# A change to a kernel

A Trainium2 kernel in raw Bass. Each change is traced through the code before it is run; then its result is given, and at the end why.

## The inputs

From the reference program:

~~~python
kernel_name = 'mk_hybrid_d1_jaxref_r4_e774d6'
~~~

The reference program's inputs, by name, type and shape:

~~~text
L0_attn_a_x: float32 [8, 2048, 256]
L0_attn_a_in_proj_w: float32 [512, 256]
L0_attn_a_sel_proj_w: float32 [2072, 256]
L0_attn_a_out_proj_w: float32 [256, 512]
L0_attn_a_A_log: float32 [8]
L0_attn_a_dt_bias: float32 [8]
L0_attn_a_rms_weight: float32 [512]
L0_attn_b_in_w: float32 [256, 768]
L0_attn_b_in_b: float32 [768]
L0_attn_b_short_w: float32 [768, 3]
L0_attn_b_short_b: float32 [768]
L0_attn_b_mlp_w1: float32 [3, 64]
L0_attn_b_mlp_b1: float32 [64]
L0_attn_b_mlp_w2: float32 [64, 64]
L0_attn_b_mlp_b2: float32 [64]
L0_attn_b_mlp_w3: float32 [64, 64]
L0_attn_b_mlp_b3: float32 [64]
L0_attn_b_mlp_wo: float32 [64, 256]
L0_attn_b_freq: float32 [1, 64]
L0_attn_b_filt_bias: float32 [256]
L0_attn_b_out_w: float32 [256, 256]
L0_attn_b_out_b: float32 [256]
L0_ffn_W_r: float32 [256, 256]
L0_ffn_W_k: float32 [256, 256]
L0_ffn_W_v: float32 [256, 256]
L0_ffn_mu_r: float32 [256]
L0_ffn_mu_k: float32 [256]
~~~

## The kernel

This version passes the check below. Parts that the changes do not touch are left out, as marked.

~~~python
import numpy as np
import concourse.bass as bass
from concourse import mybir
from collections import namedtuple
from contextlib import ExitStack
F32 = mybir.dt.float32
F32R = mybir.dt.float32r
ALU = mybir.AluOpType
ACT = mybir.ActivationFunctionType
BATCH, SEQ, DIM = 8, 2048, 256
HEADS, HEAD_U, STATE = 8, 64, 128
TOK = 128
CHUNKS = SEQ // TOK
TILES = BATCH * CHUNKS
COLS = TILES * HEADS
KT = DIM // 128
GROUP = 4
# ... lines 18 to 25 stand in the diff
TWO_PI_LO = float(2.0 * np.pi - 6.28125)
SIN_LIMIT = 3.1415925
def wait(eng, sem, value):
    if isinstance(value, int) and value <= 0:
        return
    eng.wait_ge(sem, value)
def over(ap, n):
    return ap.unsqueeze(len(ap.shape)).broadcast_to(list(ap.shape) + [n])
def normalise_tokens(nc, ctx, t):
    sb = lambda name, shape, dt=F32: ctx.enter_context(nc.sbuf_tensor(name, shape, dt))
    ps = lambda name, shape, dt=F32: ctx.enter_context(nc.psum_tensor(name, shape, dt))
    sem = lambda name: ctx.enter_context(nc.semaphore(name))
    w_scal = sb("w_scal", [128, KT, 32])
    R, GROUPS, LAGS, PEELED = 4, TILES // 4, 4, 2
    xg = [sb(f"xg{u}", [128, 4, DIM]) for u in range(R)]
    two = lambda name, shape: [sb(f"{name}{p}", shape) for p in range(2)]
# ... lines 42 to 66 left out
    with nc.Block() as block:
        @block.sync
        def _(sp):
            sp.wait_ge(consts, 1)
            sp.dma_start(w_scal[:, :, 0:24], t["w_scal"].rearrange("(k p) n -> p k n", p=128)).then_inc(w_in, 16)
# ... lines 72 to 99 left out
            g_.tensor_tensor(t["bound"][:, :], t["upto"][:, :], t["ident"][:, :], ALU.subtract)
            pool.drain()
            g_.tensor_scalar(t["bound"][:, :], t["bound"][:, :], BEYOND, None, ALU.mult)
            pool.drain()
            g_.tensor_tensor(t["bound"][:, :], t["bound"][:, :], t["ident"][:, :], ALU.add)
# ... lines 105 to 141 left out
        def _(pe):
# ... lines 143 to 162 left out
            def scalars_over(n, g, v):
# ... lines 164 to 166 left out
                nc.tensor.transpose(p_sc[p][:, :, :].rearrange("p q n -> p (q n)"), scT[p][:, :], t["ident"][:, :]).then_inc(scal_ready, 1)
# ... lines 168 to 173 left out
        def _(act):
# ... lines 175 to 185 left out
            def take_rows(n, g, v):
# ... lines 187 to 189 left out
                nc.scalar.copy(scT[p][:, :], p_scT[p][:, :]).then_inc(rows_taken, 1)
# ... lines 191 to 194 left out
            for p in range(2):
                act.wait_ge(xt_out[p], 16 * GROUPS // 2)
def scan_and_filter(nc, ctx, t):
    sb = lambda name, shape, dt=F32: ctx.enter_context(nc.sbuf_tensor(name, shape, dt))
    sem = lambda name: ctx.enter_context(nc.semaphore(name))
    HALF = SEQ // 2
    params = sb("params_all", [128, TILES, P_ALL])
# ... lines 202 to 208 stand in the diff
    params_flat = params[:, :, :].rearrange("p t n -> p (t n)")
    pos = params_flat[0:3, 0:SEQ]
    w1, w2, w3, wo = sb("mlp_w1", [3, FILT]), sb("mlp_w2", [128, FILT]), sb("mlp_w3", [128, FILT]), sb("mlp_wo", [128, DIM])
    freq_b = sb("freq_b", [128, 4])
    h, r, m = sb("mlp_h", [128, HALF]), sb("mlp_r", [128, HALF]), sb("mlp_m", [128, HALF])
    taps = sb("taps", [128, KT, TOK - 1 + SEQ])
# ... lines 215 to 217 left out
    pp = [ctx.enter_context(nc.psum_tensor(f"p_sp{k}", [128, COLS], F32)) for k in range(3)]
    ph = ctx.enter_context(nc.psum_tensor("p_mlp", [128, HALF], F32))
    names = "small_in weights_in weights_hi weights_done scan_dve scan_act scan_pe layer_out reduced sine taps_out stored".split()
    DT, LOGS, OMD, ANGLES, TURNED, PARAMS = range(1, 7)
    SOFT, EL, EXPS, SINES = range(1, 5)
    CUMULATED, SUMS, ROWS = range(1, 4)
    s = {n: sem("sf_" + n) for n in names}
    as3 = lambda ap: ap.rearrange("p (t h) -> p t h", h=HEADS)
    col = lambda at: params[:, :, at:at + HEADS]
    w_u, w_bc, in_w = t["w_u_sb"], t["w_bc_sb"], t["in_w_sb"]
    LAYERS = ((w1, pos), (w2, h), (w3, h))
    outs = ((ph, 0, 0), (pp[0], 0, 1), (pp[1], 1, 0), (pp[2], 1, 1))
    with nc.Block() as block:
        @block.sync
        def _(sp):
            by_k = lambda name: t[name].rearrange("(k p) n -> p k n", p=128)
            sp.dma_start(dt_bias[:, :], t["dt_bias"].partition_broadcast(128)).then_inc(s["small_in"], 16)
            sp.dma_start(a_neg[:, :], t["A_log"].partition_broadcast(128)).then_inc(s["small_in"], 16)
            sp.dma_start(pos, t["pos"]).then_inc(s["small_in"], 16)
            sp.dma_start(w1[:, :], t["mlp_w1"]).then_inc(s["small_in"], 16)
            for half in range(2):
                rows = slice(half * FILT, (half + 1) * FILT)
                for dst, src in ((w2, "mlp_w2"), (w3, "mlp_w3"), (wo, "mlp_wo"), (freq_b, "freq_b")):
                    sp.dma_start(dst[rows, :], t[src]).then_inc(s["small_in"], 16)
            for dst, src in ((raw_bc, by_k("w_bc")), (raw_u, by_k("w_u")), (raw_in, by_k("in_w")),
# ... lines 243 to 245 left out
                sp.dma_start(dst, src).then_inc(s["weights_in"], 16)
            sp.wait_ge(s["weights_done"], 1)
            for k in range(KT):
                sp.dma_start(taps[:, k, TOK - 1:], t["decay"][k * 128:(k + 1) * 128, :]).then_inc(s["weights_in"], 16)
# ... lines 250 to 259 stand in the diff
            w_out, rms_w, mu, mu_rest = t["w_out_sb"], t["rms_w_sb"], t["mu_sb"], t["mu_rest_sb"]
# ... lines 261 to 267 stand in the diff
            for k in range(4):
                g_.tensor_scalar(w_out[:, k, :], w_out[:, k, :], rms_w[:, k:k + 1], None, ALU.mult)
# ... lines 270 to 277 left out
            for n, (raw, (hi, lo)) in enumerate(((raw_bc, w_bc), (raw_u, w_u), (raw_in, in_w))):
                pool.wait_ge(s["weights_hi"], n + 1)
                for k in range(KT):
# ... lines 281 to 286 stand in the diff
            v_ = nc.vector
            scal = t["scal"]
# ... lines 289 to 309 left out
            v_.scalar_tensor_tensor(out=arr["m"][:, :], in0=arr["dt"][:, :], scalar=-1.0, in1=arr["dt"][:, :],
                                    op0=ALU.mult, op1=ALU.max).then_inc(s["scan_dve"], 1)
            reduce_layer(0)
            dve.wait_ge(s["scan_act"], SOFT)
# ... lines 314 to 318 left out
            v_.reciprocal(arr["m2"][:, :], arr["e2"][:, :])
            v_.tensor_tensor(as3(arr["dth"][:, :]), as3(arr["dt"][:, :]), scal[:, :, 16:24], ALU.mult)
            v_.tensor_tensor(as3(arr["a"][:, :]), as3(arr["dt"][:, :]),
                             a_neg[:, :].unsqueeze(1).broadcast_to([128, TILES, HEADS]), ALU.mult)
# ... lines 323 to 329 stand in the diff
            reduce_layer(1)
            dve.wait_ge(s["scan_pe"], CUMULATED)
            off4 = off.rearrange("p (b c h) -> p b c h", b=BATCH, c=CHUNKS)
# ... lines 333 to 341 left out
            dve.drain().then_inc(s["scan_dve"], 1)
            for shift, dst in ((0.0, turn), (0.25, arr["m"][:, :])):
# ... lines 344 to 354 left out
                if shift:
                    v_.tensor_scalar(dst, dst, 2.0 * np.pi * shift, None, ALU.add)
                    dve.drain()
                v_.tensor_scalar(dst, dst, SIN_LIMIT, -SIN_LIMIT, ALU.min, ALU.max)
# ... lines 359 to 366 stand in the diff
            v_.reciprocal(arr["e1"][:, :], arr["e2"][:, :])
            dve.drain()
            v_.scalar_tensor_tensor(out=col(P_RHO), in0=as3(arr["gam"][:, :]), scalar=TINY, in1=as3(arr["e1"][:, :]), op0=ALU.max, op1=ALU.mult)
            dve.wait_ge(s["scan_act"], SINES)
            pair = params[:, :, P_SIN:P_SIN + 16].rearrange("p t (h s) -> p t h s", s=2)
            v_.tensor_copy(col(P_COS), as3(arr["dt"][:, :]))
# ... lines 373 to 378 stand in the diff
            dve.drain().then_inc(s["scan_dve"], 1)
            reduce_layer(2)
# ... lines 381 to 387 left out
        def _(act):
            s_ = nc.scalar
            act.wait_ge(s["scan_dve"], DT)
# ... lines 391 to 396 left out
            act.drain().then_inc(s["scan_act"], 1)
            act.wait_ge(s["reduced"], 1)
            s_.activation(h[:, :], r[:, :], ACT.Sin).then_inc(s["sine"], 1)
            act.wait_ge(s["weights_in"], 16 * 11)
            for raw, (hi, lo) in ((raw_bc, w_bc), (raw_u, w_u), (raw_in, in_w)):
                s_.copy(hi[:, :, :], raw).then_inc(s["weights_hi"], 1)
            act.wait_ge(s["reduced"], 2)
# ... lines 404 to 416 stand in the diff
            s_.activation(arr["dt"][:, :], arr["m"][:, :], ACT.Sin)
            act.drain().then_inc(s["scan_act"], 1)
            act.wait_ge(s["reduced"], 3)
            s_.activation(h[:, :], r[:, :], ACT.Sin).then_inc(s["sine"], 1)
        @block.tensor
        def _(pe):
            mm = nc.tensor.matmul
            def filter_layer(layer):
                w, src = LAYERS[layer]
# ... lines 426 to 438 left out
            pe.wait_ge(s["scan_dve"], LOGS)
# ... lines 440 to 443 left out
            pe.wait_ge(s["scan_dve"], OMD)
# ... lines 445 to 450 left out
            pe.wait_ge(s["scan_dve"], ANGLES)
            for q in range(2):
                c = slice(q * 512, (q + 1) * 512)
                mm(pp[0][:, c], t["upto"][:, :], arr["a"][:, c], start=True, stop=True)
                mm(pp[1][:, c], t["after"][:, :], arr["a"][:, c], start=True, stop=True)
# ... lines 456 to 463 stand in the diff
            for bank, k, half in outs:
                rows = slice(half * FILT, (half + 1) * FILT)
                for q in range(2):
                    c = slice(q * 512, (q + 1) * 512)
                    last = mm(bank[:, c], wo[rows, k * 128:(k + 1) * 128], h[rows, c], start=True, stop=True)
                last.then_inc(s["layer_out"], 1)
def mixer_and_first_ffn(nc, ctx, t):
# ... lines 471 to 481 stand in the diff
    two = lambda name, shape, dt=F32: [sb(f"{name}{p}", shape, dt) for p in range(2)]
    xnT_raw = two("xnT_raw", [128, KT, TOK])
    xnT = [two(f"xnT{p}", [128, KT, TOK], F32R) for p in range(2)]
    par = two("par", [128, QUAD, P_ALL])
# ... lines 486 to 492 stand in the diff
    y_sq, half_sum, y_sum, ms_eps, y_rstd = sb("y_sq", [128, 512]), sb("half_sum", [128, 256]), sb("y_sum", [128, 128]), sb("ms_eps", [128, 1]), sb("y_rstd", [128, 1])
    x = two("x_quad", [128, QUAD, DIM])
    xn = {n: sb(f"xn_{n}", [128, QUAD, DIM]) for n in (1, 2)}
# ... lines 496 to 499 left out
    k_sq, gate = sb("k_sq", [128, KT, SPAN]), sb("gate", [128, QUAD, DIM])
    x2T = two("x2T", [128, KT, SPAN], F32R)
    conv, vx = sb("conv", [128, 6, SPAN]), sb("vx", [128, KT, SPAN])
    up_last, up_kept, up_before, halo, halo_more = (sb(n, [128, 6, 2]) for n in ("up_last", "up_kept", "up_before", "halo", "halo_more"))
# ... lines 504 to 515 stand in the diff
                               "residual2", "rstd2", "norm2", "x2n_over", "x2_hi", "x2_lo", "load_xnT0", "load_xnT1", "load_el0", "load_el1"), 2)
    PER_QUAD |= dict.fromkeys(BY_GROUP, 2 * QUAD)
    PER_QUAD |= dict.fromkeys(("widen", "took", "taps"), 6)
    def wait_for(eng, step, i):
        if step[:-1] in BY_GROUP:
            step, i = step[:-1], 2 * i + int(step[-1])
        each = 16 if step.startswith(("load", "store")) else 1
        wait(eng, s[step], min(i + 1, PER_QUAD.get(step, QUAD) * QUADS) * each if isinstance(i, int) else (i + 1) * each)
    def wait_loaded(eng, what, w):
        wait(eng, s[f"{what}{w.p}"], 16 * ((w.n - w.p) // 2 + 1) if isinstance(w.n, int) else 8 * (w.n + (2 - w.p)))
# ... lines 526 to 536 left out
    def bank_read(eng, uses, key, n):
        at = [name for name, _, _, _ in uses].index(key)
        if isinstance(n, int):
            for m, (_, reader, each, off) in enumerate(uses):
                wait_for(eng, reader, each * (n - (0 if m < at else 1)) + off)
        else:
            _, reader, each, off = uses[at - 1]
            wait_for(eng, reader, each * n + (off - (0 if at else each)))
    BC = "bc"
    heads = lambda ap: ap.rearrange("p (h n) -> p h n", h=GROUP)
# ... lines 547 to 549 left out
    of_group = lambda at, w, g: par[w.p][:, w.q, at + g * GROUP:at + (g + 1) * GROUP]
# ... lines 551 to 554 left out
            def tile(q, lag, step, *args):
                i = QUAD * n + q - lag
                if 0 <= i < TILES:
                    step(i, Place(i // QUAD, i % QUAD, i // QUAD % 2), *args)
            def quad(lag, step, *args):
                if 0 <= n - lag < QUADS:
                    step(n - lag, (n - lag) % 2, *args)
            body(tile, quad, n)
    with nc.Block() as block:
        @block.sync
        def _(sp):
            at = lambda n: n if isinstance(n, int) else sp.snap(n)
# ... lines 567 to 578 left out
            def load_el(i, w):
                rows_at, freed = at(i * (HEADS * TOK)), at(2 * i - 2)
                wait(sp, s["take_y"], freed)
                src = el_rows[bass.ds(rows_at, HEADS * TOK)]
# ... lines 583 to 585 left out
            def load_par(n, pp):
                par_at, freed = at(n * (QUAD * P_ALL)), at(n * QUAD - QUAD)
                taken = at(n * (2 * QUAD) - 2 * QUAD)
                wait(sp, s["carry_state"], freed)
# ... lines 590 to 595 stand in the diff
                wait(sp, s["store_x2"], stored)
                sp.dma_start(x[pp][:, :, :], rows("x", block_at)).then_inc(s[f"load_x{pp}"], 16)
# ... lines 598 to 601 left out
            def store_conv(n, pp):
                tok_at, done = at(n * SPAN), at(n * 1)
                wait_for(sp, "short_filter", done)
                sp.dma_start(flat["x0T_dram"][:, :, bass.ds(tok_at, SPAN)], conv[:, 0:KT, :]).then_inc(s["store_x0"], 16)
# ... lines 606 to 618 stand in the diff
                        quad(2, store_conv)
            rounds(body)
# ... lines 621 to 623 left out
        def _(pe):
            mm, tp = nc.tensor.matmul, nc.tensor.transpose
            pe.wait_ge(s["setup"], 1)
            def project_bc(i, w, g, c):
                wait_for(pe, "split_rest", i)
                wait_for(pe, f"rotate_{BC[c]}{1 - g}", i - 1 + g)
                for n, (p, q, k) in enumerate(SPLIT):
                    last = mm(p_bc[c][:, :], xnT[w.q % 2][p][:, k, :], w_bc[q][:, k, c * 1024 + g * W4:c * 1024 + (g + 1) * W4],
# ... lines 632 to 641 stand in the diff
                for n, (p, q, k) in enumerate(SPLIT):
                    last = mm(p_gram[:, :], xnT[w.q % 2][p][:, k, :], w_u[q][:, k, :], start=(n == 0), stop=(n == len(SPLIT) - 1))
# ... lines 644 to 650 left out
            def gram(i, w, g):
                wait_for(pe, f"copy_b{g}", i)
                wait_for(pe, f"copy_c{g}", i)
# ... lines 654 to 657 left out
                last.then_inc(s["gram"], 1)
            def outputs(i, w, g):
                wait_for(pe, f"mix{g}", i)
# ... lines 661 to 673 left out
                last.then_inc(s["outputs"], 1)
# ... lines 675 to 689 left out
            def sum_over(j, w, n, q):
                wait_for(pe, "pair_sums", j)
                bank_read(pe, BANK_POST[Y_BANK[q]], f"sum_over{q}", n)
                mm(p_post[Y_BANK[q]][:, 0:1], y_sum[:, :], t["ones"][:, 0:1], start=True, stop=True).then_inc(s["sum_over"], 1)
# ... lines 694 to 727 left out
            def x2n_over(n, pp):
# ... lines 729 to 734 left out
            def widen(n, pp, e):
# ... lines 736 to 792 left out
        def _(act):
            s_ = nc.scalar
            def split_xnT(i, w):
# ... lines 796 to 798 left out
                s_.copy(xnT[w.q % 2][0][:, :, :], xnT_raw[w.q % 2][:, :, :]).then_inc(s["split_hi"], 1)
            def exponentials(i, w, g):
                wait_for(act, f"logs{g}", i)
                wait_for(act, f"mix{g}", i - 1)
                s_.activation(decay[g][:, :], p_arg[:, :], ACT.Exp).then_inc(s["exp"], 1)
            def own_bounds(i, w, g):
                wait_loaded(act, "load_par", w)
                wait_for(act, f"own{g}", i - 1)
# ... lines 807 to 809 left out
                last.then_inc(s["diagonal"], 1)
            def copy_turned(i, w, g, c):
                wait_for(act, f"over_{BC[c]}{g}", i)
                wait_for(act, f"gram{g}", i - 1)
                if c == 1:
                    wait_for(act, f"outputs{g}", i - 1)
                s_.copy(turned_t[g][c][:, :], p_tr[:, :]).then_inc(s[f"copy_{BC[c]}"], 1)
            def copy_state(i, w):
                wait_for(act, "turn_state", i)
                wait_for(act, "outputs1", i - 1)
                s_.copy(state[1 - w.q % 2][:, :], p_tr[:, :]).then_inc(s["copy_state"], 1)
            def square_y(j, w):
                wait_for(act, "take_y1", j)
                wait_for(act, "pair_sums", j - 1)
                s_.activation(y_sq[:, :], yT[w.q % 2][:, :], ACT.Square, scale=float((HEADS * HEAD_U) ** -0.5)).then_inc(s["square_y"], 1)
            def mean_square(j, w, q):
                wait_for(act, "sum_over", j)
                wait_for(act, "scan_rstd", j - 1)
                s_.activation(ms_eps[:, :], p_post[Y_BANK[q]][:, 0:1], ACT.Identity, bias=rms_eps[:, :]).then_inc(s["mean_sq"], 1)
            def normalised(n, pp, which, half):
                wait_for(act, f"rstd{which}", 2 * n + half)
                wait_for(act, "xn_over" if which == 1 else "x2n_over", 2 * (n - 1) + 1)
                for q in (2 * half, 2 * half + 1):
                    last = s_.activation(xn[which][:, q, :], x[pp][:, q, :], ACT.Identity, scale=rstd[which][:, q:q + 1], bias=shift[which][:, q:q + 1])
                last.then_inc(s[f"norm{which}"], 1)
# ... lines 835 to 843 left out
            def relu_squared(n, pp, e):
                wait_for(act, "key", 2 * n + e)
                wait_for(act, "value", 2 * (n - 1) + 1)
                s_.activation(k_sq[:, e, :], p_post[e][:, :], ACT.Relu).then_inc(s["relu"], 1)
                act.drain()
                s_.activation(k_sq[:, e, :], k_sq[:, e, :], ACT.Square).then_inc(s["key_sq"], 1)
            def tanh(n, pp, h):
                wait_for(act, "receptance", 2 * n + h)
                wait_for(act, "residual2", 2 * (n - 1) + h)
                s_.activation(gate[:, 2 * h:2 * h + 2, :], p_post[1 - h][:, :].rearrange("p (q c) -> p q c", q=2), ACT.Tanh, scale=0.5).then_inc(s["tanh"], 1)
            def x2_hi(n, pp, k):
                wait_for(act, "x2n_over", 2 * n + k)
                wait_for(act, "widen", 6 * (n - 1) + 5)
                s_.copy(x2T[0][:, k, :], p_post[k][:, :]).then_inc(s["x2_hi"], 1)
            def take_up(n, pp, e):
                wait_for(act, "widen", 6 * n + e)
                wait_for(act, "halo", n)
                wait_for(act, "short_filter", n - 1)
                if e < KT:
                    wait_for(act, "store_x0", n - 1)
                column = p_post[W_BANK[e]]
# ... lines 865 to 870 stand in the diff
                    tile(q, 1, exponentials, 1)
                    if q == 1:
                        quad(2, x2_hi, 0)
# ... lines 874 to 914 left out
        def _(pool):
            g_ = nc.gpsimd
            for p in range(2):
                g_.memset(state[p][:, :], 0.0)
                g_.memset(state_p[p][:, :], 0.0)
# ... lines 920 to 937 stand in the diff
                if c == 0:
                    wait_for(pool, "new_state", i - 2)
                g_.tensor_tensor(turned(w, g, c)[:, :], rot1[c][:, :], rot2[c][:, :], ALU.add).then_inc(s[f"turn_{BC[c]}"], 1)
            def decay_values(i, w):
                wait_for(pool, "gate_values", i)
                wait_for(pool, "new_state", i - 1)
                g_.tensor_tensor(all_heads(u_w[:, :]), all_heads(u_g[:, :]), over(param(P_W, w), HEAD_U), ALU.mult).then_inc(s["weigh_values"], 1)
# ... lines 945 to 959 left out
            def layer_rstd(n, pp, which, half):
                wait_for(pool, f"residual{which}", 4 * n + 2 * half + 1 if which == 1 else 2 * n + half)
                wait_for(pool, f"norm{which}", 2 * (n - 1) + half)
# ... lines 963 to 966 left out
                g_.tensor_tensor(shift[which][:, c], minus_mean[which][:, c], rstd[which][:, c], ALU.mult).then_inc(s[f"rstd{which}"], 1)
# ... lines 968 to 975 left out
            def before_filter(n, pp):
                wait_for(pool, "took", 6 * (n - 1) + 5)
                wait_for(pool, "short_filter", n - 1)
# ... lines 979 to 986 left out
                g_.tensor_tensor(halo[:, :, 0], halo[:, :, 0], halo_more[:, :, 0], ALU.add).then_inc(s["halo"], 1)
            split_xnT(0, Place(0, 0, 0))
            def body(tile, quad, n):
# ... lines 990 to 1002 stand in the diff
                    tile(q, 0, add_turned, 1, 0)
                    if q == 0:
# ... lines 1005 to 1013 left out
        def _(dve):
            v_ = nc.vector
            def rotate(i, w, g, c):
# ... lines 1017 to 1019 left out
                wait_loaded(dve, "load_par", w)
# ... lines 1021 to 1023 left out
                v_.tensor_tensor(parts(rot2[c][:, :]), parts(p_bc[c][:, :])[:, :, ::-1, :],
                                 over(sin.rearrange("p (h s) -> p h s", s=2), STATE // 2), ALU.mult).then_inc(s[f"rotate_{BC[c]}"], 1)
            def gate_values(i, w):
# ... lines 1027 to 1029 left out
                v_.tensor_tensor(all_heads(u_g[:, :]), all_heads(p_gram[:, :]), over(param(P_G, w), HEAD_U), ALU.mult).then_inc(s["gate_values"], 1)
            def cut_decay(i, w, g):
                wait_for(dve, f"diagonal{g}", i)
                wait_for(dve, f"exp{g}", i)
                v_.tensor_tensor(decay[g][:, :], decay[g][:, :], own[g][:, :], ALU.min).then_inc(s["own"], 1)
            def weigh_gram(i, w, g):
                wait_for(dve, f"gram{g}", i)
                wait_for(dve, f"own{g}", i)
                wait_for(dve, f"outputs{g}", i - 1)
                v_.tensor_tensor(mix[g][:, :], p_gram[:, :], decay[g][:, :], ALU.mult).then_inc(s["mix"], 1)
            def take_y(i, w, g):
                wait_for(dve, f"outputs{g}", i)
# ... lines 1042 to 1047 left out
                v_.tensor_tensor(yT[w.q % 2][:, g * H64:(g + 1) * H64], p_y[:, 0:H64], y_from[g][:, :], ALU.add).then_inc(s["take_y"], 1)
# ... lines 1049 to 1052 left out
            def moments(which, places, src, by):
# ... lines 1054 to 1060 left out
                v_.tensor_scalar(var_eps[which][:, c], mean_var[which][:, c, 1], LN_EPS, None, ALU.add).then_inc(s[by], 1)
# ... lines 1062 to 1091 left out
            def x2_lo(n, pp, k):
                wait_for(dve, "x2_hi", 2 * n + k)
                v_.tensor_tensor(x2T[1][:, k, :], p_post[k][:, :], x2T[0][:, k, :].bitcast(F32), ALU.subtract).then_inc(s["x2_lo"], 1)
            def taps(n, pp, e):
# ... lines 1096 to 1102 left out
            def short_filter(n, pp):
# ... lines 1104 to 1109 left out
                v_.tensor_tensor(by_tile(vx[:, :, :])[:, :, ::-1], by_tile(conv[:, 4:6, :]), by_tile(conv[:, 2:4, :]), ALU.mult).then_inc(s["short_filter"], 1)
# ... lines 1111 to 1154 left out
def long_convolution(nc, ctx, t):
    sb = lambda name, shape, dt=F32: ctx.enter_context(nc.sbuf_tensor(name, shape, dt))
    sem = lambda name: ctx.enter_context(nc.semaphore(name))
    U, Q, SLOTS = 4, 4, 8
    H, LAGS64 = TOK // 2, 2 * CHUNKS
    PAIRS, QUADS = DIM // 2, DIM // U
    ident = t["ident"]
# ... lines 1162 to 1186 left out
    ROW = TOK - 1 + SEQ
    taps = t["taps_dram"].rearrange("d n -> (d n)")
    with nc.Block() as block:
        @block.sync
        def _(sp):
            flat = {n: t[n].rearrange("c t n -> (c t n)") for n in ("vxT_dram", "x0T_dram", "yT_dram")}
            QUAD = U * TILES * TOK
            rows = lambda name, m: flat[name][m * QUAD:(m + 1) * QUAD].rearrange("(u t n) -> t u n", u=U, t=TILES)
            def fill(n):
                slot = n % SLOTS
                wait(sp, conv_ready, n - SLOTS + 1)
                for c in range(2):
                    src = taps[(2 * n + c) * ROW + H:(2 * n + c + 1) * ROW]
# ... lines 1200 to 1257 left out
        def _(pe):
            mm, tp = nc.tensor.matmul, nc.tensor.transpose
# ... lines 1260 to 1334 left out
def project_and_second_ffn(nc, ctx, t):
    sb = lambda name, shape, dt=F32: ctx.enter_context(nc.sbuf_tensor(name, shape, dt))
    two = lambda name, shape: [sb(f"{name}_{p}", shape) for p in range(2)]
# ... lines 1338 to 1340 left out
    R, SLOTS = 8, 4
    load_in = [ctx.enter_context(nc.semaphore(f"load{u}")) for u in range(SLOTS)]
    stored = [ctx.enter_context(nc.semaphore(f"stored{u}")) for u in range(SLOTS)]
    ident = t["ident"]
# ... lines 1345 to 1352 left out
    x_r, x_k, tanh_r, k_sq = two("x_r3", [128, KT, TOK]), two("x_k3", [128, KT, TOK]), two("tanh3", [128, DIM]), two("k_sq3", [128, KT, TOK])
# ... lines 1354 to 1357 left out
    def wait_for(eng, step, i):
        wait(eng, s[step], i + 1)
    def in_slot(sem, each, g, v, back=0):
        return sem[v % SLOTS], each * (R // SLOTS * g + (v - back) // SLOTS + 1)
    LAGS = 6
# ... lines 1363 to 1375 left out
    with nc.Block() as block:
        @block.sync
        def _(sp):
            at = lambda n: n if isinstance(n, int) else sp.snap(n)
# ... lines 1380 to 1442 left out
        def _(act):
            s_ = nc.scalar
# ... lines 1445 to 1456 left out
            def r_and_k(g, v):
# ... lines 1458 to 1464 left out
                s_.activation(tanh_r[p][:, :], p_rk[p][:, 0:DIM], ACT.Tanh, scale=0.5).then_inc(s["r_and_k2"], 1)
# ... lines 1466 to 1471 left out
        def _(pe):
            mm, tp = nc.tensor.matmul, nc.tensor.transpose
# ... lines 1474 to 1513 left out
        def _(dve):
# ... lines 1515 to 1537 left out
            def output(g, v):
# ... lines 1539 to 1543 left out
                wait(dve, *in_slot(stored, 16, g, v, SLOTS))
                v_.scalar_tensor_tensor(out=out[v % SLOTS][:, :], in0=gated[p][:, :], scalar=0.5, in1=x3[v % R][:, :], op0=ALU.mult, op1=ALU.add).then_inc(s["output2"], 1)
            def body(on):
                on(0, add_and_stats)
                on(2, shift_mix)
                on(4, output)
# ... lines 1550 to 1562 stand in the diff
            t[n] = nc.dram_tensor(n, (DIM, TILES, TOK), F32, kind="Internal").ap()
        keepers = lambda name, shape: ctx.enter_context(nc.sbuf_tensor(name, shape, F32))
        for n in ("w_r", "w_k", "w_v"):
            t[n + "_sb"] = keepers(n + "_sb", [128, KT, DIM])
        t["mu_sb"] = keepers("mu_sb", [128, 2, KT])
        with ExitStack() as mixer:
# ... lines 1569 to 1580 stand in the diff
                    scan_and_filter(nc, c, t)
            with ExitStack() as c:
                mixer_and_first_ffn(nc, c, t)
        with ExitStack() as c:
# ... lines 1585 to 1591 stand in the diff
    import concourse.bacc as _bacc
    from concourse import mybir as _mybir
    from concourse.bass_utils import run_bass_kernel_spmd as _run
# ... lines 1595 to 1597 left out
    order = (_np.arange(2 * HEADS)[:, None] * STATE
             + _np.concatenate([_np.arange(0, STATE, 2), _np.arange(1, STATE, 2)])[None]).reshape(-1)
    where = _np.linspace(0.0, 1.0, SEQ, dtype=f32)
    turn = (2.0 * _np.pi * _np.linspace(0.0, SEQ - 1.0, SEQ) / SEQ).astype(f32) * f32(1e-4)
# ... lines 1602 to 1614 stand in the diff
        "w_r": a["ffn_W_r"].T, "w_k": a["ffn_W_k"].T, "w_v": a["ffn_W_v"].T,
        "mu": _np.stack([a["ffn_mu_r"].reshape(KT, 128).T, a["ffn_mu_k"].reshape(KT, 128).T], axis=1),
        "in_w": a["b_in_w"], "in_b": a["b_in_b"].reshape(-1, 128).T,
# ... lines 1618 to 1626 left out
~~~

## The check

Each version is built for the chip and then run in the instruction-level simulator with its race detector on. The run must end, and the outputs must be finite and agree with the reference within bounds. A version can fail by a data race, a semaphore race, a deadlock, NaN or inf, wrong values, a read of memory that it has not written, or a refusal by the build. The simulator fills memory that was never written with NaN and refuses most reads of bytes that still belong to an earlier tile.

## Change 1, to the kernel above

~~~diff
--- before.py
+++ after.py
@@ -18,8 +18,8 @@
 INNER = 3 * DIM
 FILT = 64
 LN_EPS, RMS_EPS = 1e-5, 1e-6
-P_COS, P_SIN, P_A, P_G, P_RHO, P_W, P_EL, P_ET, P_ALL = 0, 8, 24, 40, 48, 56, 64, 72, 76
-P_EARLY = P_G
+P_COS, P_SIN, P_G, P_RHO, P_W, P_EL, P_ET, P_ALL = 0, 8, 24, 32, 40, 48, 56, 60
+PIECES, GRID = 4, 98304.0
 BEYOND, TINY = 1e38, 1e-30
 ROUND = 12582912.0
 TWO_PI_HI = 6.28125
@@ -202,7 +202,8 @@
     arr = {n: sb("sp_" + n, [128, COLS]) for n in ("e1", "e2", "dt", "dth", "gam", "a", "m", "m2")}
     scal_flat = t["scal"][:, :, :].rearrange("p t n -> p (t n)")
     off, ang, turn = (scal_flat[:, k * COLS:(k + 1) * COLS] for k in range(3))
-    a_hi = sb("sp_a_hi", [128, COLS], F32R)
+    cum = [sb(f"sp_cum{p}", [128, COLS]) for p in range(PIECES)]
+    coarse, fine = cum[0], cum[2]
     omd = sb("sp_omd", [128, COLS + HEADS])
     dt_bias, a_neg = sb("dt_bias", [128, HEADS]), sb("a_neg", [128, HEADS])
     el_rows = arr["dth"][:, :].rearrange("p (b n) -> p b n", b=BATCH)
@@ -250,10 +251,12 @@
             sp.wait_ge(s["scan_dve"], PARAMS)
             sp.dma_start(t["params_dram"], params[:, :, :]).then_inc(s["stored"], 16)
             sp.dma_start(t["el_dram"].rearrange("(b p) n -> p b n", p=128), el_rows).then_inc(s["stored"], 16)
+            for p in range(PIECES):
+                sp.dma_start(t["cum_dram"][p].rearrange("(b c) n -> c b n", c=128), cum[p][:, :].rearrange("c (b n) -> c b n", b=BATCH)).then_inc(s["stored"], 16)
             for k in range(KT):
                 sp.wait_ge(s["taps_out"], 2 * k + 2)
                 sp.dma_start(t["taps_dram"][k * 128:(k + 1) * 128, :], taps[:, k, :]).then_inc(s["stored"], 16)
-            sp.wait_ge(s["stored"], 64)
+            sp.wait_ge(s["stored"], 16 * (4 + PIECES))
         @block.gpsimd
         def _(pool):
             g_ = nc.gpsimd
@@ -261,7 +264,6 @@
             short, in_b, all_taps_b, keep = t["short_sb"], t["in_b_sb"], t["all_taps_b_sb"], t["keep_sb"]
             g_.memset(keep[:, :], 1.0)
             g_.memset(t["rms_eps_sb"][:, :], RMS_EPS)
-            g_.tensor_copy(t["after_r"][:, :], t["after"][:, :])
             pool.drain()
             g_.memset(keep[:, :].rearrange("p (b c) -> p b c", b=BATCH)[:, :, 0], 0.0)
             pool.wait_ge(s["weights_in"], 16 * 11)
@@ -281,6 +283,13 @@
                     g_.tensor_tensor(lo[:, k, :], raw[:, k, :], hi[:, k, :].bitcast(F32), ALU.subtract)
             pool.drain()
             g_.memset(taps[:, :, 0:TOK - 1], 0.0)
+            pool.drain().then_inc(s["weights_done"], 1)
+            pool.wait_ge(s["scan_dve"], LOGS)
+            g_.tensor_scalar(coarse[:, :], arr["a"][:, :], GRID, None, ALU.add)
+            pool.drain()
+            g_.tensor_scalar(coarse[:, :], coarse[:, :], GRID, None, ALU.subtract)
+            pool.drain()
+            g_.tensor_tensor(fine[:, :], arr["a"][:, :], coarse[:, :], ALU.subtract)
             pool.drain().then_inc(s["weights_done"], 1)
         @block.vector
         def _(dve):
@@ -323,7 +332,6 @@
             dve.drain().then_inc(s["scan_dve"], 1)
             v_.tensor_tensor(arr["gam"][:, :], arr["m2"][:, :], arr["dt"][:, :], ALU.mult)
             v_.tensor_scalar(arr["m2"][:, :], arr["m2"][:, :], -1.0, 1.0, ALU.mult, ALU.add)
-            v_.tensor_copy(a_hi[:, :], arr["a"][:, :])
             dve.drain()
             v_.tensor_tensor(omd[:, 0:COLS], arr["m2"][:, :], arr["dt"][:, :], ALU.mult)
             dve.drain().then_inc(s["scan_dve"], 1)
@@ -359,8 +367,6 @@
                 dve.drain()
             dve.drain().then_inc(s["scan_dve"], 1)
             dve.wait_ge(s["weights_done"], 1)
-            v_.tensor_copy(col(P_A), as3(a_hi[:, :].bitcast(F32)))
-            v_.tensor_tensor(col(P_A + HEADS), as3(arr["a"][:, :]), as3(a_hi[:, :].bitcast(F32)), ALU.subtract)
             v_.tensor_scalar(arr["e2"][:, :], arr["e1"][:, :], 1e-30, None, ALU.max)
             v_.tensor_copy(col(P_G), as3(arr["e1"][:, :]))
             dve.drain()
@@ -373,6 +379,8 @@
             v_.tensor_copy(pair[:, :, :, 1], as3(off))
             v_.tensor_scalar(pair[:, :, :, 0], as3(off), -1.0, None, ALU.mult)
             dve.wait_ge(s["scan_act"], EXPS)
+            for k in range(2):
+                v_.tensor_tensor(cum[2 * k + 1][:, :].bitcast(F32R), pp[1 + k][:, :], cum[2 * k][:, :], ALU.subtract)
             by_seq = params[:, :, :].rearrange("p (b c) n -> p b c n", b=BATCH)
             v_.memset(by_seq[:, :, 0, P_EL:P_ALL], 0.0)
             v_.memset(el_rows[0:HEADS, :, :], 0.0)
@@ -404,13 +412,16 @@
             s_.activation(h[:, :], r[:, :], ACT.Sin).then_inc(s["sine"], 1)
             act.wait_ge(s["scan_pe"], SUMS)
             act.wait_ge(s["weights_done"], 1)
-            s_.activation(col(P_EL), as3(pp[0][:, :]), ACT.Exp).then_inc(s["scan_act"], 1)
+            s_.activation(col(P_EL), as3(pp[0][:, :]), ACT.Exp)
             s_.activation(col(P_W), as3(pp[1][:, :]), ACT.Exp)
             for e in range(2):
                 rows = slice(e * HEAD_U, (e + 1) * HEAD_U)
                 s_.activation(params[rows, :, P_ET:P_ET + HEADS // 2], as3(pp[2][rows, :])[:, :, e::2], ACT.Exp)
+            act.drain().then_inc(s["scan_act"], 1)
             act.wait_ge(s["scan_pe"], ROWS)
             s_.activation(el_rows, pp[0][:, :].rearrange("p (b n) -> p b n", b=BATCH), ACT.Exp)
+            for k in range(2):
+                s_.copy(cum[2 * k][:, :].bitcast(F32R), pp[1 + k][:, :])
             act.drain().then_inc(s["scan_act"], 1)
             act.wait_ge(s["scan_dve"], TURNED)
             s_.activation(off, turn, ACT.Sin)
@@ -456,8 +467,10 @@
                 last = mm(pp[2][:, c], t["ones"][:, :], arr["a"][:, c], start=True, stop=True)
             last.then_inc(s["scan_pe"], 1)
             pe.wait_ge(s["scan_act"], EL)
-            for b in range(BATCH):
-                last = mm(pp[0][:, b * TOK:(b + 1) * TOK], arr["a"][:, b * 128:(b + 1) * 128], t["upto"][:, :], start=True, stop=True)
+            pe.wait_ge(s["weights_done"], 2)
+            for dst, src in ((pp[0], arr["a"]), (pp[1], coarse), (pp[2], fine)):
+                for b in range(BATCH):
+                    last = mm(dst[:, b * TOK:(b + 1) * TOK], src[:, b * 128:(b + 1) * 128], t["upto"][:, :], start=True, stop=True)
             last.then_inc(s["scan_pe"], 1)
             pe.wait_ge(s["scan_act"], EXPS)
             pe.wait_ge(s["sine"], 3)
@@ -471,11 +484,12 @@
     sb = lambda name, shape, dt=F32: ctx.enter_context(nc.sbuf_tensor(name, shape, dt))
     W4 = GROUP * STATE
     H64 = GROUP * HEAD_U
+    GROUPS = HEADS // GROUP
     QUAD = 4
     QUADS = TILES // QUAD
     SPAN = QUAD * TOK
-    ident, upto, after, bound = t["ident"], t["upto"], t["after"], t["bound"]
-    w_u, w_bc, in_w, after_r = t["w_u_sb"], t["w_bc_sb"], t["in_w_sb"], t["after_r"]
+    ident, bound = t["ident"], t["bound"]
+    w_u, w_bc, in_w = t["w_u_sb"], t["w_bc_sb"], t["in_w_sb"]
     w_out, in_b, short, all_taps_b = t["w_out_sb"], t["in_b_sb"], t["short_sb"], t["all_taps_b_sb"]
     w_r, w_k, w_v, mu, mu_rest = t["w_r_sb"], t["w_k_sb"], t["w_v_sb"], t["mu_sb"], t["mu_rest_sb"]
     keep, rms_eps = t["keep_sb"], t["rms_eps_sb"]
@@ -486,7 +500,8 @@
     rot1, rot2 = two("rot1_", [128, W4]), two("rot2_", [128, W4])
     turned_b, turned_c = [two(f"turned_b{g}", [128, W4]) for g in range(2)], two("turned_c", [128, W4])
     turned_t = [two(f"turned_t{g}", [128, W4]) for g in range(2)]
-    steps = two("steps", [128, W4], F32R)
+    sums_t, sums_s = two("sums_t", [128, GROUPS, W4], F32R), sb("sums_s", [128, 2 * QUAD, TOK], F32R)
+    ROWS = PIECES * HEADS
     decay, own, mix = two("decay", [128, W4]), two("own", [128, W4]), two("mix", [128, W4])
     u_g, u_w, state, state_p = sb("u_g", [128, 512]), sb("u_w", [128, 512]), two("state", [128, 512]), two("state_p", [128, 512])
     y_from, yT, el = two("y_from", [128, H64]), two("yT", [128, 512]), two("el", [128, 4, TOK])
@@ -504,12 +519,12 @@
     bank = [ctx.enter_context(nc.psum_tensor(f"bank{k}", [128, 512], F32)) for k in range(8)]
     p_bc, p_tr, p_arg, p_gram, p_y, p_post = bank[0:2], bank[2], bank[3], bank[4], bank[5], bank[6:8]
     p_state = p_arg
-    names = ("project_b project_c rotate_b rotate_c turn_b turn_c over_b over_c copy_b copy_c steps logs exp diagonal own gram mix outputs take_y "
+    names = ("project_b project_c rotate_b rotate_c turn_b turn_c over_b over_c copy_b copy_c logs exp diagonal own gram mix outputs take_y "
              "values gate_values weigh_values new_state fade carry_state turn_state copy_state split_hi split_rest sum_over mean_sq square_y pair_sums scan_rstd project_out "
              "residual1 rstd1 norm1 xn_over first_column shifted mixed key relu key_sq receptance tanh value gated residual2 rstd2 norm2 "
-             "x2n_over x2_hi x2_lo widen took taps halo short_filter setup load_xnT0 load_xnT1 load_par0 load_par1 load_x0 load_x1 load_el0 load_el1 "
+             "x2n_over x2_hi x2_lo widen took taps halo short_filter setup load_xnT0 load_xnT1 load_par0 load_par1 load_x0 load_x1 load_el0 load_el1 load_sums0 load_sums1 load_pick picked "
              "store_x2 store_x0 store_vx").split()
-    BY_GROUP = set(names[:19])
+    BY_GROUP = set(names[:18])
     s = {n: ctx.enter_context(nc.semaphore(n)) for n in names}
     PER_QUAD = dict.fromkeys(("store_x2", "store_x0", "store_vx", "first_column", "halo", "short_filter"), 1)
     PER_QUAD |= dict.fromkeys(("rstd1", "norm1", "xn_over", "shifted", "mixed", "key", "relu", "key_sq", "receptance", "tanh", "value", "gated",
@@ -590,6 +605,16 @@
                 wait(sp, s["take_y"], taken)
                 sp.dma_start(par[pp][:, :, :], flat["params_dram"][:, bass.ds(par_at, QUAD * P_ALL)]
                              .rearrange("p (q n) -> p q n", q=QUAD)).then_inc(s[f"load_par{pp}"], 16)
+            def load_sums(n, pp):
+                wait(sp, s["setup"], 1)
+                wait_for(sp, "logs1", QUAD * (n - 1) - 1)
+                for p in range(PIECES):
+                    tiles = t["cum_dram"][p, n * SPAN // TOK * HEADS:(n + 1) * SPAN // TOK * HEADS, :]
+                    at = ROWS + p * QUAD
+                    sp.dma_start(sums_t[pp][at:at + QUAD, :, :].bitcast(F32), tiles.rearrange("(q g h) n -> q g (h n)", q=QUAD, g=GROUPS))\
+                        .then_inc(s[f"load_sums{pp}"], 16)
+                    sp.dma_start(sums_s[p * HEADS:(p + 1) * HEADS, pp * QUAD:(pp + 1) * QUAD, :].bitcast(F32), tiles.rearrange("(q h) n -> h q n", q=QUAD))\
+                        .then_inc(s[f"load_sums{pp}"], 16)
             def load_x(n, pp):
                 block_at, read, stored = at(n * BLOCK), at(2 * n - 2), at(16 * n - 16)
                 wait(sp, s["norm2"], read)
@@ -606,13 +631,17 @@
                 sp.dma_start(flat["vxT_dram"][:, :, bass.ds(tok_at, SPAN)], vx[:, :, :]).then_inc(s["store_vx"], 16)
             for i in range(2):
                 load_xnT(i, Place(0, i, 0))
+            sp.dma_start(gate[:, :, :], t["pick"][0:128].rearrange("r (q n) -> r q n", q=QUAD)).then_inc(s["load_pick"], 16)
+            sp.dma_start(k_sq[64:128, :, :], t["pick"][128:192].rearrange("r (k n) -> r k n", k=KT)).then_inc(s["load_pick"], 16)
             load_par(0, 0)
+            load_sums(0, 0)
             def body(tile, quad, n):
                 for q in range(QUAD):
                     tile(q, -2, load_xnT)
                     tile(q, 0, load_el)
                     if q == 1:
                         quad(-1, load_par)
+                        quad(-1, load_sums)
                         quad(2, store_x2)
                         quad(0, load_x)
                     if q == 3:
@@ -632,10 +661,10 @@
                               start=(n == 0), stop=(n == len(SPLIT) - 1))
                 last.then_inc(s[f"project_{BC[c]}"], 1)
             def decay_logs(i, w, g):
-                wait_for(pe, f"steps{g}", i)
+                wait(pe, s["picked"], 1)
+                wait(pe, s[f"load_sums{w.p}"], 16 * 2 * PIECES * (w.n // 2 + 1))
                 bank_read(pe, BANK_ARG, f"logs{g}", i)
-                mm(p_arg[:, :], after_r[:, :], steps[0][:, :], start=True, stop=False)
-                mm(p_arg[:, :], after_r[:, :], steps[1][:, :], start=False, stop=True).then_inc(s["logs"], 1)
+                mm(p_arg[:, :], sums_s[:, w.p * QUAD + w.q, :], sums_t[w.p][:, g, :], start=True, stop=True).then_inc(s["logs"], 1)
             def project_u(i, w):
                 wait_for(pe, "split_rest", i)
                 bank_read(pe, BANK_GRAM, "values", i)
@@ -865,6 +894,14 @@
                 s_.activation(up_last[:, e, :], column[:, SPAN - 2:SPAN], ACT.Identity, bias=in_b[:, e:e + 1])
                 s_.activation(conv[:, e, :], column[:, :], ACT.Identity, scale=short[:, e, 2:3], bias=all_taps_b[:, e:e + 1]).then_inc(s["took"], 1)
             split_xnT(0, Place(0, 0, 0))
+            act.wait_ge(s["load_pick"], 32)
+            flat_gate, flat_k = (ap[:, :, :].rearrange("r q n -> r (q n)") for ap in (gate, k_sq))
+            s_.copy(sums_s[ROWS:2 * ROWS, :, :], flat_gate[ROWS:2 * ROWS, :].rearrange("r (m n) -> r m n", n=TOK))
+            s_.copy(sums_s[64:128, :, :], flat_k[64:128, :].rearrange("r (m n) -> r m n", n=TOK))
+            for p in range(2):
+                s_.copy(sums_t[p][0:ROWS, :, :], flat_gate[0:ROWS, :].rearrange("r (g n) -> r g n", g=GROUPS))
+                s_.copy(sums_t[p][64:128, :, :], flat_gate[64:128, :].rearrange("r (g n) -> r g n", g=GROUPS))
+            act.drain().then_inc(s["picked"], 1)
             def body(tile, quad, n):
                 for q in range(QUAD):
                     tile(q, -1, split_xnT)
@@ -920,18 +957,14 @@
             g_.memset(x_last[:, :], 0.0)
             g_.memset(minus_one[:, :], -1.0)
             g_.memset(up_last[:, :, :], 0.0)
+            pool.drain()
+            for p in range(2):
+                g_.memset(sums_t[p][ROWS:2 * ROWS, :, :].bitcast(F32), 0.0)
             pool.drain().then_inc(s["setup"], 1)
             def split_xnT(i, w):
                 wait_for(pool, "split_hi", i)
                 g_.tensor_tensor(xnT[w.q % 2][1][:, :, :], xnT_raw[w.q % 2][:, :, :], xnT[w.q % 2][0][:, :, :].bitcast(F32),
                                  ALU.subtract).then_inc(s["split_rest"], 1)
-            def masked_steps(i, w, g):
-                wait_loaded(pool, "load_par", w)
-                wait_for(pool, f"logs{1 - g}", i - 1 + g)
-                for p in range(2):
-                    last = g_.tensor_tensor(heads(steps[p][:, :]), upto[:, :].unsqueeze(1).broadcast_to([128, GROUP, TOK]),
-                                            over(of_group(P_A + p * HEADS, w, g), TOK), ALU.mult)
-                last.then_inc(s["steps"], 1)
             def add_turned(i, w, g, c):
                 wait_for(pool, f"rotate_{BC[c]}{g}", i)
                 wait_for(pool, f"over_{BC[c]}{g}", i - 1)
@@ -990,13 +1023,11 @@
                 for q in range(QUAD):
                     tile(q, -1, split_xnT)
                     tile(q, 2, pair_sums)
-                    tile(q, 0, masked_steps, 0)
                     tile(q, 0, add_turned, 0, 1)
                     tile(q, 1, decay_values)
                     tile(q, 0, add_turned, 0, 0)
                     tile(q, 1, fade_state)
                     tile(q, 2, scan_rstd)
-                    tile(q, 0, masked_steps, 1)
                     tile(q, 0, add_turned, 1, 1)
                     if q == 0:
                         quad(2, layer_rstd, 2, 0)
@@ -1550,13 +1581,13 @@
             rounds(dve, body)
 def build(nc, t):
     with ExitStack() as ctx:
-        const = lambda name, dt=F32: ctx.enter_context(nc.sbuf_tensor(name, [128, 128], dt))
-        for n in ("ident", "upto", "after", "ones", "nxt", "wrap", "bound"):
-            t[n] = const(n)
+        for n in ("ident", "ones", "bound"):
+            t[n] = ctx.enter_context(nc.sbuf_tensor(n, [128, 128], F32))
         t["minus_half"] = ctx.enter_context(nc.sbuf_tensor("minus_half", [128, 4], F32))
         t["xnT_dram"] = nc.dram_tensor("xnT_dram", (TILES, 128, KT, TOK), F32, kind="Internal").ap()
         t["params_dram"] = nc.dram_tensor("params_dram", (128, TILES, P_ALL), F32, kind="Internal").ap()
         t["el_dram"] = nc.dram_tensor("el_dram", (COLS, TOK), F32, kind="Internal").ap()
+        t["cum_dram"] = nc.dram_tensor("cum_dram", (PIECES, COLS, TOK), F32, kind="Internal").ap()
         t["taps_dram"] = nc.dram_tensor("taps_dram", (DIM, TOK - 1 + SEQ), F32, kind="Internal").ap()
         t["x2_dram"] = nc.dram_tensor("x2_dram", (TILES * TOK, DIM), F32, kind="Internal").ap()
         for n in ("x0T_dram", "vxT_dram", "yT_dram"):
@@ -1569,12 +1600,13 @@
             weight = lambda name, shape, dt=F32: mixer.enter_context(nc.sbuf_tensor(name, shape, dt))
             for n, width in (("w_u", 512), ("w_bc", 2048), ("in_w", INNER)):
                 t[n + "_sb"] = [weight(f"{n}{p}", [128, KT, width], F32R) for p in range(2)]
-            t["after_r"] = weight("after_r", [128, 128], F32R)
             for n, shape in (("w_out", [128, 4, DIM]), ("rms_w", [128, 4]), ("in_b", [128, 6]), ("short", [128, 6, 4]), ("all_taps_b", [128, 6]),
                              ("mu_rest", [128, 2, KT]), ("keep", [128, TILES // 4]), ("rms_eps", [128, 1])):
                 t[n + "_sb"] = weight(n, shape)
             with ExitStack() as early:
                 t["scal"] = early.enter_context(nc.sbuf_tensor("scal", [128, TILES, 24], F32))
+                for n in ("upto", "after", "nxt", "wrap"):
+                    t[n] = early.enter_context(nc.sbuf_tensor(n, [128, 128], F32))
                 with ExitStack() as c:
                     normalise_tokens(nc, c, t)
                 with ExitStack() as c:
@@ -1585,7 +1617,7 @@
             long_convolution(nc, c, t)
         with ExitStack() as c:
             project_and_second_ffn(nc, c, t)
-_OWN = ("x", "w_scal", "dt_bias", "A_log", "pos", "mlp_w1", "mlp_w2", "mlp_w3", "mlp_wo", "freq_b", "decay",
+_OWN = ("x", "pick", "w_scal", "dt_bias", "A_log", "pos", "mlp_w1", "mlp_w2", "mlp_w3", "mlp_wo", "freq_b", "decay",
         "w_u", "w_bc", "w_out", "rms_w", "w_r", "w_k", "w_v", "mu", "in_w", "in_b", "short", "filt_bias", "out_w", "out_b")
 def kernel(**inputs):
     import numpy as _np
@@ -1602,13 +1634,18 @@
     pos = _np.stack([where, _np.cos(turn), -_np.sin(turn)]).astype(f32)
     deltas = _np.linspace(_np.log(0.01) / 1.5, _np.log(0.01) / 0.3, DIM).astype(f32)
     decay = _np.exp(-where[None, :] * _np.abs(deltas)[:, None]).astype(f32)
+    eye, half = _np.eye(HEADS), _np.arange(TOK // 2)[:, None]
+    which = _np.zeros((64, HEADS))
+    which[0:32], which[32:48] = -_np.tile(eye, (PIECES, 1)), _np.tile(_np.eye(4), (PIECES, 2))
+    token = _np.arange(HEADS * TOK)[None] % TOK
+    pick = _np.concatenate([which.repeat(TOK, axis=1), _np.where(token < 2 * half, -1e30, 0.0), _np.where(token // 2 == half, 1.0, 0.0)]).astype(f32)
     arrays = {
         "x": a["a_x"].reshape(TILES * TOK, DIM),
         "w_scal": a["a_sel_proj_w"][2 * HEADS * STATE:].T,
         "dt_bias": a["a_dt_bias"], "A_log": a["a_A_log"],
         "pos": pos, "mlp_w1": a["b_mlp_w1"], "mlp_w2": a["b_mlp_w2"], "mlp_w3": a["b_mlp_w3"], "mlp_wo": a["b_mlp_wo"],
         "freq_b": _np.stack([a["b_freq"][0], a["b_mlp_b1"], a["b_mlp_b2"], a["b_mlp_b3"]], axis=1),
-        "decay": decay,
+        "decay": decay, "pick": pick,
         "w_u": a["a_in_proj_w"].T,
         "w_bc": a["a_sel_proj_w"][order].T,
         "w_out": a["a_out_proj_w"].T, "rms_w": a["a_rms_weight"].reshape(-1, 128).T,
~~~

### Trace

1. The diff, hunk by hunk.
- Constants: P_A and P_EARLY go, P_ALL goes 76→60, PIECES=4 and GRID=98304 arrive.
- scan SBUF: `a_hi` goes, four `cum` [128,1024] arrive, with `coarse`=cum[0] and `fine`=cum[2].
- scan SP: four `cum_dram` stores, with the final wait 64→128.
- scan Pool: the `after_r` copy goes; a coarse/fine split is added after LOGS, with a second `weights_done`.
- scan DVE: the `a_hi` work goes; two subtractions from pp[1], pp[2] are added.
- scan ACT: the EL increment moves to a drain; copies pp[1], pp[2] → cum[0], cum[2].
- scan PE: waits `weights_done` 2; 24 row matmuls instead of 8.
- mixer: `steps` becomes `sums_t`, `sums_s`; semaphores `load_sums0/1`, `load_pick`, `picked`; `names[:18]`.
- mixer SP: `load_sums` and pick loads into `gate`, `k_sq`. PE: one matmul in `decay_logs`. ACT: pick copies. Pool: memset of rows 32:64, `masked_steps` gone.
- build and host: four constants move to `early`, `cum_dram` is added, `pick` (192×1024) is added.

2. Pool split. `pool.wait_ge(s["scan_dve"], LOGS)` needs 2: the increment on the `m` op is DT=1, and the drain after `arr["a"]` is written is 2. The three Pool ops are separated by drains. Can this block anything? The first `weights_done` fires before the wait, so SP, ACT and DVE (all waiting for 1) are released as before. PE's wait for 2 depends only on Pool, and Pool on `weights_in`, on DVE's LOGS and on ACT's three `weights_hi`, which ACT issues before its SUMS wait. No cycle.

3. Row matmuls overwrite pp[0..2]. Are the old contents still being read? ACT reads pp[0] (P_EL), pp[1] (P_W) and pp[2] (P_ET), then `act.drain().then_inc(s["scan_act"], 1)` gives EL=2, which PE awaits. The moved increment is exactly what covers pp[1] and pp[2]. The scan_act count stays SOFT 1, EL 2, EXPS 3, SINES 4.

4. `coarse` and `fine` are matmul sources and then ACT destinations. ACT writes cum[0], cum[2] after `scan_pe` ROWS, set by the last of 24 matmuls. The Trainium skill's TensorE page states that matmuls complete in program order, so all source reads are over.

5. DVE reads pp[1], pp[2] after EXPS, while PE also waits EXPS before the output layer rewrites those banks. Is this a race? PE also has `pe.wait_ge(s["sine"], 3)`. The third sine follows ACT's `reduced` 3, produced by `reduce_layer(2)`, issued after `dve.drain().then_inc` (PARAMS), which follows the subtractions. That chain puts PE's write after both reads. ACT's own reads of these banks were drained at EXPS, so no ACT/DVE bank overlap arises. Each subtraction has one PSUM operand.

6. Stores: SP waits PARAMS; DVE waited EXPS, so ACT's cum[0], cum[2] are covered transitively. DMAs: params, el, 4 cum, 2 taps = 8, and 8·16=128=`16 * (4 + PIECES)`. Row `b*128+c` of cum_dram is column b·128+c of (tile, head), as the matmul's lhsT slice gives.

7. Host tables against the matmul. Rows 0–31 of sums_s are cum[p] by head; rows 0–31 of sums_t are −1 at the matching head, giving −cum[s]. Row 32+4p+q of sums_t is cum[p] of tile q; sums_s there is `tile(eye(4),(4,2))` repeated, 1 where m%4==q, with m=4·w.p+w.q. That gives +cum[t]. Rows 48–63 are zero on both sides (memset, zero pick). Rows 64–127: s in pair `half` selects −1e30 where t<2·half. The one unmasked illegal entry, s=2half+1, t=2half, has a finite exponential and `own`=0 from `bound`; `ALU.min` gives 0. Old `after`/`upto` summed a over s<k≤t, which is cum[t]−cum[s].

8. Values. GRID is 1.5·2^16, so coarse steps are 2^-7 and their sums are exact at moderate sizes. Each sum goes out as an F32R value plus an F32R remainder. DMAs bitcast both sides to F32, so no cast DMA arises. No mask row multiplies an infinity.

9. `load_sums` loop. `rounds(body)` tests `if 0 <= i < TILES`, so n is an integer. `n * SPAN // TOK * HEADS`=32n. The wait: 2·(4(n−1)−1)+1+1=8(n−1). n=0 and 1 skip; n=2 waits 8 (quad 0); n=31 waits 240. With buffer n%2, quad n−2 is finished. PE's wait is 128·(n//2+1): n=0→128, n=2→256, n=31→2048; each load posts 8·16=128. Loads n and n+2 cannot both be in flight, since n+2 waits on logs that waited for n.
Does this wait add a deadlock? The preceding `load_par(n)` waits `take_y` ≥ 8(n−1), which already follows logs1 of the same tile.

10. Initial fill. `load_sums(0,0)` waits `setup`, after Pool's memset of rows 32:64, so DMA rows 32–47 land later. ACT writes disjoint rows of sums_t (0:32, 64:128) and sums_s (32:128); DMA fills sums_s 0:32. `load_pick` 32 requires both pick DMAs in full. Later ACT writes of `gate` (`tanh`) and `k_sq` follow `act.drain()`. `picked` gates PE. Only `gate[0:128]` and `k_sq[64:128]` are read, all loaded. Partition starts are 0, 32, 64.

11. Removed `masked_steps`: waits lost are `load_par` and `logs{1-g}` on Pool. `decay_values` still waits `gate_values`, behind DVE's rotate with its `wait_loaded`. `add_turned` keeps rotate, over and new_state. `names[:18]` ends at `take_y`: ten names through copy_c, then eight.

12. Space and names. scan grows 16384−4096−8192−512=3584 B, about 195 KB in all of about 212,800. The mixer grows 12288−4096−512−2048−512=5120 B; printed buffers give about 201.6 KB, and lines 496–499 are left out, so the total cannot be formed. Left-out uses of P_EARLY, `upto` or `after` cannot be seen either. Printed uses of the moved constants are inside `early`.

13. No fault found. The riskiest access is DVE's read of pp[1], pp[2] against PE's output layer, closed by `pe.wait_ge(s["sine"], 3)`. The remaining doubt is SBUF space in the mixer. The forecast is a pass.

Verdict before the run: it passes the check (chance of passing: 77 in 100).

### Result

The version passed the check.

## Why change 1 passed

A near version produced NaN or inf:

~~~text
NonfiniteError: dt.float32@bank3_set:[[512, 128], [1, 512]]_acted has 11337 nonfinite elements, 17.29888916015625%
~~~

From that version to this one:

~~~diff
--- before.py
+++ after.py
@@ -632,5 +632,6 @@
             for i in range(2):
                 load_xnT(i, Place(0, i, 0))
-            sp.dma_start(gate[0:2 * ROWS, :, :], t["pick"].rearrange("r (q n) -> r q n", q=QUAD)).then_inc(s["load_pick"], 16)
+            sp.dma_start(gate[:, :, :], t["pick"][0:128].rearrange("r (q n) -> r q n", q=QUAD)).then_inc(s["load_pick"], 16)
+            sp.dma_start(k_sq[64:128, :, :], t["pick"][128:192].rearrange("r (k n) -> r k n", k=KT)).then_inc(s["load_pick"], 16)
             load_par(0, 0)
             load_sums(0, 0)
@@ -894,8 +895,11 @@
                 s_.activation(conv[:, e, :], column[:, :], ACT.Identity, scale=short[:, e, 2:3], bias=all_taps_b[:, e:e + 1]).then_inc(s["took"], 1)
             split_xnT(0, Place(0, 0, 0))
-            act.wait_ge(s["load_pick"], 16)
+            act.wait_ge(s["load_pick"], 32)
+            flat_gate, flat_k = (ap[:, :, :].rearrange("r q n -> r (q n)") for ap in (gate, k_sq))
+            s_.copy(sums_s[ROWS:2 * ROWS, :, :], flat_gate[ROWS:2 * ROWS, :].rearrange("r (m n) -> r m n", n=TOK))
+            s_.copy(sums_s[64:128, :, :], flat_k[64:128, :].rearrange("r (m n) -> r m n", n=TOK))
             for p in range(2):
-                s_.copy(sums_t[p][0:ROWS, :, :], gate[0:ROWS, :, :].rearrange("r q n -> r (q n)").rearrange("r (g n) -> r g n", g=GROUPS))
-            s_.copy(sums_s[ROWS:2 * ROWS, :, :], gate[ROWS:2 * ROWS, :, :].rearrange("r q n -> r (q n)").rearrange("r (m n) -> r m n", n=TOK))
+                s_.copy(sums_t[p][0:ROWS, :, :], flat_gate[0:ROWS, :].rearrange("r (g n) -> r g n", g=GROUPS))
+                s_.copy(sums_t[p][64:128, :, :], flat_gate[64:128, :].rearrange("r (g n) -> r g n", g=GROUPS))
             act.drain().then_inc(s["picked"], 1)
             def body(tile, quad, n):
@@ -957,8 +961,4 @@
             for p in range(2):
                 g_.memset(sums_t[p][ROWS:2 * ROWS, :, :].bitcast(F32), 0.0)
-            pool.drain()
-            for p in range(2):
-                g_.memset(sums_t[p][2 * ROWS:, :, :].bitcast(F32), 0.0)
-            g_.memset(sums_s[2 * ROWS:, :, :].bitcast(F32), 0.0)
             pool.drain().then_inc(s["setup"], 1)
             def split_xnT(i, w):
@@ -1635,8 +1635,9 @@
     deltas = _np.linspace(_np.log(0.01) / 1.5, _np.log(0.01) / 0.3, DIM).astype(f32)
     decay = _np.exp(-where[None, :] * _np.abs(deltas)[:, None]).astype(f32)
-    pick = _np.zeros((2 * PIECES * HEADS, HEADS), f32)
-    pick[:PIECES * HEADS] = -_np.tile(_np.eye(HEADS), (PIECES, 1))
-    pick[PIECES * HEADS:PIECES * HEADS + PIECES * 4] = _np.tile(_np.eye(4), (PIECES, 2))
-    pick = pick.repeat(TOK, axis=1)
+    eye, half = _np.eye(HEADS), _np.arange(TOK // 2)[:, None]
+    which = _np.zeros((64, HEADS))
+    which[0:32], which[32:48] = -_np.tile(eye, (PIECES, 1)), _np.tile(_np.eye(4), (PIECES, 2))
+    token = _np.arange(HEADS * TOK)[None] % TOK
+    pick = _np.concatenate([which.repeat(TOK, axis=1), _np.where(token < 2 * half, -1e30, 0.0), _np.where(token // 2 == half, 1.0, 0.0)]).astype(f32)
     arrays = {
         "x": a["a_x"].reshape(TILES * TOK, DIM),
~~~

The new `decay_logs` forms cum[t] − cum[s] for every pair of tokens with one matmul, `mm(p_arg[:, :], sums_s[:, w.p * QUAD + w.q, :], sums_t[w.p][:, g, :], ...)`. The removed `masked_steps` multiplied by `upto`. Where t < s the difference is a sum of steps with its sign turned; the steps are negative decays (likely, `a_neg` being filled in left-out lines), so it is positive and can pass the range of `ACT.Exp` in fp32.

What holds it is the mask in `pick`: `_np.where(token < 2 * half, -1e30, 0.0)` reaches rows 64 to 127 of `sums_t`, and `_np.where(token // 2 == half, 1.0, 0.0)` the same rows of `sums_s`. Each s selects one row, so t < 2·half gets −1e30 and an exponential of 0. Only t = 2·half with s = 2·half + 1 stays unmasked, over a single step.

The near version zeroed those rows with `g_.memset(sums_t[p][2 * ROWS:, :, :].bitcast(F32), 0.0)`. Its message names `bank3`, which is `p_arg`, and `_acted`, the Exp output: 11337 of 65536 elements, 17.3 percent. The rule comes from the message: a nonfinite activation output is refused at once, although a later `ALU.min` against `own` would likely cut it.

On a chip. No chip run of this version is shown, and a pass in the simulator leaves that open.

The trace in hindsight. The forecast was right. Step 7 decided it: it worked out the mask and the single illegal entry left per odd s. It did not say that the exponential overflows without the mask, and step 13 called "DVE's read of pp[1], pp[2] against PE's output layer" the riskiest access, while the near run failed at `p_arg`.

Recounted and right: 8(n−1), 240, 2048, 128 for the stores, 3584 B, 5120 B, 18 names. Step 8 is false in one detail: `load_sums` bitcasts only its destinations, `cum_dram` being F32 already; its conclusion that no DMA casts stands.

Steps resting on left-out lines include 5 (`reduce_layer`), 7 (`own_bounds`, and how `after` is filled), 9 (`rounds`), 11 (`gate_values` and the order of DVE's steps) and 12 (the totals near 195 KB and 201.6 KB). The pass settles the space doubt and any unseen use of the moved constants, for this build.

To carry over. When a masked sum before an exponential is replaced by a difference of running sums, check that the entries which a later `min` would discard keep a finite exponential, for example by pushing them to large negative values before it, since the check refuses a nonfinite activation output at once.
